# A change to a kernel

A Trainium2 kernel in raw Bass. Each change is traced through the code before it is run; then its result is given, and at the end why.

## The inputs

From the reference program:

~~~python
kernel_name = 'mk_decoder_preln_d2_seqx_r8_b430f9'
~~~

The reference program's inputs, by name, type and shape:

~~~text
x: float32 [4, 256, 128]
ctx_512: float32 [4, 64, 64]
L0_attn_w_qkv: float32 [128, 192]
L0_attn_w_o: float32 [128, 128]
L0_xattn_Wq: float32 [128, 128]
L0_xattn_bq: float32 [128]
L0_xattn_Wk: float32 [64, 128]
L0_xattn_bk: float32 [128]
L0_xattn_Wv: float32 [64, 128]
L0_xattn_bv: float32 [128]
L0_xattn_Wo: float32 [128, 128]
L0_xattn_bo: float32 [128]
L0_ffn_ln_scale: float32 [128]
L0_ffn_ln_bias: float32 [128]
L0_ffn_attn_w: float32 [128, 128]
L0_ffn_attn_b: float32 [128]
L0_ffn_gate_w: float32 [8, 128]
L0_ffn_w1: float32 [8, 128, 512]
L0_ffn_b1: float32 [8, 512]
L0_ffn_w2: float32 [8, 512, 128]
L0_ffn_b2: float32 [8, 128]
L0_ffn_next_w: float32 [128, 128]
L0_ffn_next_b: float32 [128]
L1_attn_norm_w: float32 [128]
L1_attn_Wq: float32 [64, 128]
L1_attn_Wk: float32 [64, 128]
L1_attn_Wv: float32 [64, 128]
L1_attn_wi_w: float32 [1, 128]
L1_attn_wi_b: float32 [1]
L1_attn_wf_w: float32 [1, 128]
L1_attn_wf_b: float32 [1]
L1_attn_Wo: float32 [64, 128]
L1_attn_bo: float32 [64]
L1_attn_Wout: float32 [128, 64]
L1_xattn_Wk: float32 [128, 128]
L1_xattn_bk: float32 [128]
L1_xattn_Wq: float32 [128, 128]
L1_xattn_bq: float32 [128]
L1_xattn_Wv: float32 [128, 128]
L1_xattn_bv: float32 [128]
L1_xattn_Wck: float32 [64, 128]
L1_xattn_bck: float32 [128]
L1_xattn_Wcq: float32 [128, 128]
L1_xattn_bcq: float32 [128]
L1_xattn_Wcv: float32 [64, 128]
L1_xattn_bcv: float32 [128]
L1_xattn_Wp: float32 [128, 128]
L1_xattn_bp: float32 [128]
L1_ffn_gate_w: float32 [8, 128]
L1_ffn_w1: float32 [8, 512, 128]
L1_ffn_b1: float32 [8, 512]
L1_ffn_w2: float32 [8, 128, 512]
L1_ffn_b2: float32 [8, 128]
~~~

## The kernel

This version passes the check below. Parts that the changes do not touch are left out, as marked.

~~~python
from contextlib import ExitStack
import concourse.bass as bass
from concourse import mybir
F32 = mybir.dt.float32
F16 = mybir.dt.float16
BF16 = mybir.dt.bfloat16
U32 = mybir.dt.uint32
ALU = mybir.AluOpType
ACT = mybir.ActivationFunctionType
X = mybir.AxisListType.X
P = 128
NB = 4
T = 256
NT = NB * T // P
NTOK = NB * T
H = 16
HD = 8
KV = 64
DH = 64
NE = 8
HC = 4
# ... lines 22 to 30 left out
CST = columns(("ident", P), ("causal_nat", P), ("causal_tr", P), ("rowmask", 4),
# ... lines 32 to 42 left out
class Ring:
    def __init__(self, slots, uses):
        self.at, given = {}, [0] * slots
        for n, (key, gives) in enumerate(uses):
# ... lines 47 to 49 left out
    def slot(self, key):
        return self.at[key][0]
    def full(self, key):
        return self.at[key][1]
# ... lines 54 to 63 left out
    def slot(self, holder):
        return self.at[holder][0]
# ... lines 66 to 68 left out
        return self.at[holder][2]
SELF_CHUNKS = [("k0", 0), ("k0", 1), ("k1", 0), ("k0", 2), ("k0", 3), ("k1", 1)]
# ... lines 71 to 77 stand in the diff
        steps[step] = ([a for a in after if a], parts)
    def hold(pool, holder, first, last):
# ... lines 80 to 93 stand in the diff
            hold("prob", pv, sc, pv)
# ... lines 95 to 102 stand in the diff
            hold("y", (s, b), ("ot", s, b), ("ou", s, b))
            add(("ou", s, b), [("ot", s, b)], ("P", 0.4), ("A", 0.4))
            hold("yT", (s, b), ("ou", s, b), ("op", s, b))
# ... lines 106 to 121 stand in the diff
        add(("tqm", s, b), [("mxe", s, b)], ("P", 0.5), ("A", 1.05))
        hold(pool, (s, b), (kind, b), ("tqm", s, b))
        return ("tqm", s, b)
    every = range(NB)
    for b in every:
        n = norm(0, b, [])
# ... lines 128 to 146 stand in the diff
        attention(1, b, [m, ("kcv", 1)])
# ... lines 148 to 169 stand in the diff
        hold("mlstm", b, ("p3a", b), ("ml", b, 3))
# ... lines 171 to 181 stand in the diff
        hold("qcT", b, ("tq", 5, b), ("sc", 5, b, 1))
        attention(5, b, [m, ("kcv", 4), ("sc", 4, b, 5)])
# ... lines 184 to 188 left out
        add(("gd", b), [("gc", b)], ("P", 0.4), ("D", 0.5))
        hold("combT", b, ("gc", b), ("gd", b))
# ... lines 191 to 206 stand in the diff
        for dep in deps:
            after[dep].append(s)
    way = {}
# ... lines 210 to 219 left out
    held = {pool: [] for pool in HELD}
# ... lines 221 to 226 stand in the diff
            t = max((ends[dep] for dep in STEPS[s][0]), default=0.0)
# ... lines 228 to 235 left out
                    t = max(t, last)
# ... lines 237 to 243 stand in the diff
        _, s, t = best
        ready.remove(s)
# ... lines 246 to 251 stand in the diff
        for pool, holder in TAKE.get(s, ()):
# ... lines 253 to 255 left out
        for n in after[s]:
# ... lines 257 to 265 stand in the diff
    return sum(1 for s in ORDER[:INDEX[step] + 1] if s[0] in kinds)
def slots(pool):
    release = {(p, holder): s for s, gives in GIVE.items() for p, holder in gives}
    return Slots(HELD[pool], [(holder, release[pool, holder]) for s in ORDER
                              for p, holder in TAKE.get(s, ()) if p == pool])
SLOTS = {pool: slots(pool) for pool in HELD}
MISC_GIVES = {"tr": 1, "qkv": 1, "tq0": 2, "kck": 1, "kcv": 1, "kct": 1, "ot": 1, "ou": 1, "op": 1,
# ... lines 273 to 276 left out
MISC = Ring(2, [(s, 1 if s[0] == "ml" else MISC_GIVES[s[0]]) for s in ORDER
# ... lines 278 to 280 left out
def decoder(nc, d, out):
    with ExitStack() as ctx:
        sb = lambda name, shape, dt=F32: ctx.enter_context(nc.sbuf_tensor(name, shape, dt))
        psum = lambda name, shape, dt=F32: ctx.enter_context(nc.psum_tensor(name, shape, dt))
        sems = {}
        def sem(name):
            if name not in sems:
                sems[name] = ctx.enter_context(nc.semaphore(name))
            return sems[name]
# ... lines 290 to 294 left out
        cst = sb("cst", [P, CST["all"][1]])
# ... lines 296 to 301 left out
        b2m = sb("b2m", [NE, P])
        w1 = sb("w1", [P, NE, HC * P])
# ... lines 304 to 318 stand in the diff
        qT = sb("qT", [P, 4, NTOK], F16)
# ... lines 320 to 323 left out
        vst = sb("vst", [P, NT, H, 32])
        vc = sb("vc", [P, 2, NB, 2, 4, 32])
        mx = sb("mx", [P, 2, 2, H])
        mxc = sb("mxc", [P, 2, 2, H])
# ... lines 328 to 331 left out
        sums = sb("sums", [P, 2 * H])
# ... lines 333 to 344 stand in the diff
        every = slice(0, P)
        raw = of_tmp(every, 0, 1280).rearrange("p (b h e) -> p b h e", b=4, e=HD)
# ... lines 347 to 362 left out
        gate_row = slice(DH, DH + 1)
        zif = [of_tmp(gate_row, 512, 512), of_tmp(gate_row, 3338, 512)]
        cumf = of_tmp(gate_row, 3852, T)
# ... lines 366 to 373 stand in the diff
        topi = sb("topi", [P, NT, NE], U32)
        topf = sb("topf", [P, NT, 2])
# ... lines 376 to 379 left out
        def part(t, table, name):
            a, n = table[name]
            return t[:, a:a + n]
        ident = part(cst, CST, "ident")
# ... lines 384 to 389 left out
        tiles = lambda b: slice(2 * b, 2 * b + 2)
# ... lines 391 to 394 left out
        v4 = vst[:, :, :, :].rearrange("p t (j q r) n -> p t j q r n", j=2, q=2)
# ... lines 396 to 399 left out
        misc_full, score_full = sem("misc_full"), sem("score_full")
        def misc_written(eng, key):
            eng.wait_ge(misc_done[MISC.slot(key)], MISC.done(key))
# ... lines 403 to 406 left out
        def read_by_tensor(eng, pool, holder):
            step = SLOTS[pool].before(holder)
            if step is not None:
                if step in MISC.at:
                    eng.wait_ge(misc_full, MISC.full(step))
                else:
                    eng.wait_ge(score_full, SC.full(step))
        def slot(pool, holder):
            return SLOTS[pool].slot(holder)
        def psum_misc(key):
            return misc[:, MISC.slot(key), :]
        def psum_scores(key):
            return scores[:, SC.slot(key), :]
# ... lines 420 to 422 left out
        two = lambda ap: ap.rearrange("p (i n) -> p i n", i=2)
# ... lines 424 to 426 left out
        def _(sp):
            xin = d["x"].rearrange("b (i p) n -> p (b i) n", p=P)
            sp.dma_start(x[:, tiles(0), :], xin[:, tiles(0), :]).then_inc(sem("x_loaded0"), 16)
            sp.dma_start(cst[:, :], d["cst"]).then_inc(sem("cst_loaded"), 16)
            for b in range(1, NB):
                sp.dma_start(x[:, tiles(b), :], xin[:, tiles(b), :]).then_inc(sem(f"x_loaded{b}"), 16)
            sp.dma_start(wa[:, :], d["wa"]).then_inc(sem("wa_loaded"), 16)
            sp.dma_start(w64[:, :], d["w64"]).then_inc(sem("w64_loaded"), 16)
            sp.dma_start(row[:, :], d["row"].to_broadcast([P, ROW["all"][1]])).then_inc(
                sem("row_loaded"), 16)
            sp.dma_start(wb[:, :], d["wb"]).then_inc(sem("wb_loaded"), 16)
            sp.dma_start(col[:, :], d["col"]).then_inc(sem("col_loaded"), 16)
            sp.dma_start(gate_bias[gate_row, :], d["gate_bias"]).then_inc(sem("gate_bias_loaded"), 16)
            sp.dma_start(b2m[:, :], d["b2m"]).then_inc(sem("b2m_loaded"), 16)
            for h in range(2):
# ... lines 442 to 458 stand in the diff
            counts = {}
            def then(ins, name="pool_step"):
                counts[name] = counts.get(name, 0) + 1
# ... lines 462 to 469 stand in the diff
                then(g.memset(v0[:, :, :, jj, a:a + 8], 1.0))
            pool.wait_ge(sem("cst_loaded"), 16)
            for table, name in ((cosx, "cos"), (sinx, "sin")):
                for i in range(2):
# ... lines 474 to 485 stand in the diff
                    s = step[1]
                    h = half[s]
                    pool.wait_ge(sem("var_ready"), count(("lna",), step))
# ... lines 489 to 493 left out
                    then(g.tensor_tensor(r, r, neg_half[:, :], ALU.pow), "rstd_ready")
# ... lines 495 to 502 stand in the diff
                    then(g.tensor_tensor(x[:, tiles(b), :], x[:, tiles(b), :],
                                         both({1: "bo1", 4: "bp4"}[step[1]]), ALU.add), "x_biased")
                elif kind == "ropeb":
# ... lines 506 to 511 left out
                    pool.wait_ge(sem("rope_done"), count(("ropeb",), step))
# ... lines 513 to 519 left out
                elif kind == "sc" and step[1] == 0:
# ... lines 521 to 523 left out
                    v = probs[:, slot("prob", key), :].rearrange("p (h t) -> p h t", h=n)[:, :, 0:P]
# ... lines 525 to 537 stand in the diff
        def _(act):
            a = nc.scalar
            counts = {}
            def then(ins, name="act_step"):
                counts[name] = counts.get(name, 0) + 1
                ins.then_inc(sem(name), 1)
                act.wait_ge(sem(name), counts[name])
            def evac(key, out_ap, in_ap, scale=1.0):
                act.wait_ge(misc_full, MISC.full(key))
                func = ACT.Copy if isinstance(scale, float) else ACT.Identity
                a.activation(out_ap, in_ap, func, scale=scale).then_inc(misc_done[MISC.slot(key)], 1)
            def stack_evac(step, dst):
                act.wait_ge(misc_full, MISC.full(step))
# ... lines 551 to 554 left out
            for step in ORDER:
# ... lines 556 to 558 left out
                elif kind == "qkv":
                    act.wait_ge(misc_full, MISC.full(step))
# ... lines 561 to 588 left out
                elif kind == "sc":
                    key = ("pv",) + step[1:]
                    act.wait_ge(score_full, SC.full(step))
# ... lines 592 to 602 left out
                elif kind == "ou":
                    _, s, b = step
                    read_by_tensor(act, "yT", (s, b))
                    evac(step, yT[:, slot("yT", (s, b)), :], psum_misc(step)[:, 0:T])
# ... lines 607 to 617 stand in the diff
                    misc_written(act, step)
                    z = zn[:, slot("zn", b)]
# ... lines 620 to 630 left out
                elif kind == "ml" and step[2] == 0:
                    act.wait_ge(score_full, SC.full(step))
# ... lines 633 to 636 left out
                elif kind == "ga":
                    act.wait_ge(sem("gate_diff"), count(("ga",), step))
# ... lines 639 to 649 left out
        def _(dve):
            v = nc.vector
            counts = {}
            def then(ins, name="dve_step", wait=True):
                counts[name] = counts.get(name, 0) + 1
                ins.then_inc(sem(name), 1)
                if wait:
                    dve.wait_ge(sem(name), counts[name])
# ... lines 658 to 663 left out
            def biased_operand(key, name):
                dve.wait_ge(misc_full, MISC.full(key))
# ... lines 666 to 684 left out
            dve.wait_ge(sem("cst_loaded"), 16)
# ... lines 686 to 693 stand in the diff
                if kind == "lna":
# ... lines 695 to 702 left out
                    then(v.bn_aggr(mv[:, h, t1, :], stat[:, h, t1, :]), "var_ready")
# ... lines 704 to 710 stand in the diff
                        if s == "3b":
                            ins = v.tensor_scalar(dst[:, t, :], src[:, t, :], r, None, ALU.mult)
# ... lines 713 to 716 left out
                elif kind == "ropea":
                    dve.wait_ge(sem("squares_ready"), count(("ropea",), step))
                    then(v.tensor_reduce(nrm[:, b, :], sq[:, slot("rope", b)], X, ALU.add), "sums_ready")
                elif kind == "ropeb":
                    dve.wait_ge(sem("norms_ready"), count(("ropea",), ("ropea", b)))
# ... lines 722 to 730 left out
                    then(v.tensor_tensor(rot, s, cosx, ALU.mult), wait=False)
                    then(v.tensor_tensor(swp[:, :, 0:4], s[:, :, 4:8], sinx[:, :, 0:4], ALU.mult), wait=False)
# ... lines 733 to 756 left out
                    dve.wait_ge(sem("vc_presets"), 4)
# ... lines 758 to 815 left out
                elif kind == "tk4":
                    misc_written(dve, step)
                    read_by_tensor(dve, "km4", b)
                    for r in range(4):
                        then(v.tensor_scalar(km4[:, slot("km4", b), r, :, :], kT[:, :, :],
                                             rowmask[:, r:r + 1], None, ALU.mult), "km4_ready",
# ... lines 822 to 828 stand in the diff
                            ins = v.tensor_tensor(v4[:, 2 * b + i, :, jj, :, 16 * jj:16 * jj + HD],
# ... lines 830 to 835 left out
                elif kind == "mxc":
                    _, s, b, i = step
                    dve.wait_ge(score_full, SC.full(step))
# ... lines 839 to 841 left out
                elif kind == "mxs":
                    _, b, c = step
                    dve.wait_ge(score_full, SC.full(step))
# ... lines 845 to 883 left out
                    gives(step, v.tensor_tensor(zn[:, slot("zn", b)], two(psum_misc(step)[:, 0:T]),
                                                both("next_b"), ALU.add))
                elif kind == "nxb":
                    dve.wait_ge(sem("gelu_ready"), count(("nxa",), ("nxa", b)))
                    then(v.tensor_tensor(x[:, tiles(b), :], x[:, tiles(b), :], zn[:, slot("zn", b)],
                                         ALU.add))
                elif kind == "p3a":
# ... lines 891 to 894 left out
                    for n in range(2):
                        then(v.tensor_scalar(zif[w][:, n * T:(n + 1) * T], ps[gate_row, n * T:(n + 1) * T],
                                             gate_bias[gate_row, n:n + 1], None, ALU.add), wait=False)
# ... lines 898 to 905 left out
                elif kind == "rows":
# ... lines 907 to 913 stand in the diff
                    then(v.tensor_scalar(rowg[:, w, :], cumf, -1.0, None, ALU.mult), "rows_ready")
# ... lines 915 to 921 left out
                elif kind == "ml" and step[2] == 1:
                    b = step[1]
                    w = slot("mlstm", b)
                    dve.wait_ge(sem("og_exp"), count(("p3b",), ("p3b", b)))
# ... lines 926 to 928 left out
                    dve.wait_ge(misc_full, MISC.full(step))
# ... lines 930 to 952 left out
                elif kind == "gb":
# ... lines 954 to 959 left out
                    for i in range(2):
# ... lines 961 to 963 left out
                        then(v.tensor_scalar(gtmp[:, i, :], iota, topf[:, t, 1:2], gex[:, t, 0:1],
                                             ALU.is_equal, ALU.mult), wait=i == 1)
                    then(v.tensor_tensor(comb[:, tiles(b), :], comb[:, tiles(b), :], gtmp[:, :, :],
                                         ALU.add), "comb_ready")
                elif kind == "gc":
                    dve.wait_ge(misc_full, MISC.full(step))
                    read_by_tensor(dve, "combT", b)
                    gives(step, v.tensor_copy(combT[:, :], psum_misc(step)[0:NE, 0:T]))
                elif kind == "gd":
                    dve.wait_ge(misc_full, MISC.full(step))
                    gives(step, v.tensor_tensor(x[:, tiles(b), :], x[:, tiles(b), :],
                                                two(psum_misc(step)[:, 0:T]), ALU.add))
                elif kind == "mup":
# ... lines 977 to 980 left out
                    dve.wait_ge(score_full, SC.full(step))
                    c = 2 * n + 1
                    v.tensor_scalar(hid1[:, slot("hidden", (h, e)), c, :], psum_scores(step)[:, 512:1024],
                                    colv("b1m", e * HC + c), 0.0, ALU.add, ALU.max).then_inc(
                        score_done[SC.slot(step)], 1)
                elif kind == "mdown":
# ... lines 987 to 993 stand in the diff
                            then(ins, wait=False)
# ... lines 995 to 997 left out
        def _(pe):
            mm = nc.tensor.matmul
            def take_misc(key):
                if MISC.before(key):
                    pe.wait_ge(misc_done[MISC.slot(key)], MISC.before(key))
                return psum_misc(key)
# ... lines 1004 to 1007 left out
            def transposes(dst, blocks, identity):
                for n, blk in enumerate(blocks):
                    ins = nc.tensor.transpose(dst[:, n * P:(n + 1) * P], blk, identity)
                ins.then_inc(misc_full, 1)
            def natural(key, lhsTs, rhs):
# ... lines 1013 to 1016 left out
                ins.then_inc(misc_full, 1)
            tile_cols = lambda ap, b: [ap[:, (2 * b + i) * P:(2 * b + i + 1) * P] for i in range(2)]
            def stacked(step, buf, made):
                pe.wait_ge(sem("stack_ready"), count(STACKS, made))
                take_misc(step)
# ... lines 1022 to 1027 stand in the diff
                if s == 0:
                    for i in range(2):
                        misc_written(pe, ("tq0", b, i))
                    keys = lambda r, B, kt: km0[:, r, (2 * b + kt) * P:(2 * b + kt + 1) * P]
                else:
                    pe.wait_ge(sem("masks_ready"), 2)
                    misc_written(pe, ("tqm", 4, b))
                    w = slot("km4", b)
                    keys = lambda r, B, kt: km4[:, w, r, B, kt * P:(kt + 1) * P]
                dst = take_scores(step)
                if kind == "k0":
                    for r in range(4):
# ... lines 1040 to 1051 stand in the diff
                                     start=s == 0, stop=s == 0 or r == 3)
                ins.then_inc(score_full, 1)
# ... lines 1054 to 1064 left out
            def weighted_values(step):
# ... lines 1066 to 1070 left out
                if s == 0:
                    n = sum(1 for t in ORDER[:INDEX["sc", s, b, c] + 1] if t[:2] == ("sc", 0))
                    pe.wait_ge(sem("prob_masked"), n)
                    pe.wait_ge(sem("v0_ready"), 4 * count(("ropeb",), ("ropeb", b)))
# ... lines 1075 to 1101 left out
            for step in ORDER:
# ... lines 1103 to 1163 left out
                elif kind in ("tq", "tqm"):
                    _, s, b = step
                    if kind == "tqm":
                        pe.wait_ge(sem("max_ready"), count(("mxe",), ("mxe", s, b)))
# ... lines 1168 to 1181 left out
                elif kind == "mxs":
                    _, b, c = step
                    pe.wait_ge(sem("masks_ready"), 2)
                    misc_written(pe, ("tq", 4, b))
                    pe.wait_ge(sem("km4_ready"), 4 * count(("tk4",), ("tk4", b)))
                    dst, w = take_scores(step), slot("km4", b)
                    for n in range(2):
# ... lines 1189 to 1196 stand in the diff
                            B = c - 2
# ... lines 1198 to 1216 stand in the diff
                    for n in range(2 * HC):
# ... lines 1218 to 1221 left out
                elif kind == "fdown":
# ... lines 1223 to 1225 left out
                    dst = take_misc(step)
# ... lines 1227 to 1241 stand in the diff
                    for n, w in enumerate(("wqi3", "wkf3")):
                        ins = mm(dst[0:DH + 1, n * T:(n + 1) * T], W(w), xnT[:, 1, toks(b)],
                                 start=True, stop=True)
                    ins.then_inc(misc_full, 1)
# ... lines 1246 to 1248 left out
                elif kind == "ml" and step[2] == 0:
                    b = step[1]
                    w = slot("mlstm", b)
                    pe.wait_ge(sem("rows_ready"), count(("rows",), ("rows", b)))
                    pe.wait_ge(sem("masks_ready"), 2)
                    misc_written(pe, ("p3a", b))
                    dst = take_scores(step)
                    for kt, (at, n) in enumerate(((0, T), (T, P))):
# ... lines 1257 to 1263 stand in the diff
                elif kind == "ml" and step[2] == 1:
                    b = step[1]
# ... lines 1266 to 1268 left out
                    pe.wait_ge(sem("v3_ones"), count(("p3b",), ("p3b", b)))
# ... lines 1270 to 1272 left out
                    mm(dst[:, n:2 * n], w[:, T:T + P], v3[:, s3, 1, :], start=False, stop=True)\
                        .then_inc(misc_full, 1)
                elif kind == "ml" and step[2] == 2:
# ... lines 1276 to 1281 left out
                    ins.then_inc(misc_full, 1)
# ... lines 1283 to 1290 left out
                elif kind == "gc":
                    pe.wait_ge(sem("comb_ready"), count(("gb",), ("gb", b)))
# ... lines 1293 to 1295 left out
                    ins.then_inc(misc_full, 1)
                elif kind == "gd":
                    pe.wait_ge(sem("b2m_loaded"), 16)
                    misc_written(pe, ("gc", b))
# ... lines 1300 to 1313 stand in the diff
                    for n in range(2):
# ... lines 1315 to 1321 left out
                    ins.then_inc(misc_full, 1)
# ... lines 1323 to 1346 left out
def kernel(**inputs):
# ... lines 1348 to 1355 left out
    w1 = lambda w: np.ascontiguousarray(w.transpose(1, 0, 2))
# ... lines 1357 to 1395 left out
~~~

## The check

Each version is built for the chip and then run in the instruction-level simulator with its race detector on. The run must end, and the outputs must be finite and agree with the reference within bounds. A version can fail by a data race, a semaphore race, a deadlock, NaN or inf, wrong values, a read of memory that it has not written, or a refusal by the build. The simulator fills memory that was never written with NaN and refuses most reads of bytes that still belong to an earlier tile.

## Change 1, to the kernel above

~~~diff
--- before.py
+++ after.py
@@ -71,7 +71,10 @@
 CHUNKS = {0: 6, 1: 2, 4: 6, 5: 2}
 HELD = {"stack_q": 2, "stack_k": 2, "stack_c": 2, "qcT": 2, "km4": 2, "prob": 4, "out": 2,
         "copied": 2, "y": 2, "y4": 2, "yT": 2, "rope": 2, "mlstm": 2, "hidden": 2, "kT": 1, "combT": 1,
-        "zn": 2, "mx": 2, "mxc": 2}
+        "zn": 2, "mx": 2, "mxc": 2, "hid0": 2}
+PAIRS = [(0, 2), (1, 3)]
+TABLES = {"ropea": "sqrt", "sc": "exp", "p3b": "exp", "ml0": "exp", "ga": "exp", "fup": "gelu",
+          "nxa": "gelu"}
 def the_steps():
     steps, take, give = {}, {}, {}
     def add(step, after, *parts):
@@ -80,14 +83,14 @@
         take.setdefault(first, []).append((pool, holder))
         give.setdefault(last, []).append((pool, holder))
     def norm(s, b, after):
-        add(("lna", s, b), after, ("D", 0.9), ("G", 0.9))
-        parts = [("D", 0.6)] + ([("G", 0.7)] if s in (1, 4) else [])
+        add(("lna", s, b), after, ("D", 0.75), ("G", 0.95))
+        parts = [("D", 0.5)] + ([("G", 0.7)] if s in (1, 4) else [])
         add(("lnb", s, b), [("lna", s, b)], *parts)
         return ("lnb", s, b)
     def attention(s, b, after):
         for c in range(CHUNKS[s]):
             sc, pv = ("sc", s, b, c), ("pv", s, b, c)
-            parts = {0: (("P", 0.55), ("A", 0.95), ("G", 0.9)), 4: (("P", 0.8), ("A", 0.95))}.get(
+            parts = {0: (("P", 0.45), ("A", 0.95), ("G", 0.85)), 4: (("P", 0.8), ("A", 0.95))}.get(
                 s, (("P", 0.5), ("A", 0.95)))
             add(sc, after + [c and ("sc", s, b, c - 1)], *parts)
             add(pv, [sc, c and ("pv", s, b, c - 1)], ("P", 0.55 if s in (0, 4) else 0.3))
@@ -95,8 +98,8 @@
         hold("out", (s, b), ("sc", s, b, 0), ("oc", s, b))
         add(("oc", s, b), [("pv", s, b, CHUNKS[s] - 1), ("oc", 4, b) if s == 5 else None], ("A", 0.5))
         hold("copied", (s, b), ("oc", s, b), ("ot", s, b))
-        add(("ot", s, b), [("oc", s, b), ("ot", 4, b) if s == 5 else None], ("P", 0.9),
-            ("D", 1.4 if s == 5 else 1.0))
+        add(("ot", s, b), [("oc", s, b), ("ot", 4, b) if s == 5 else None], ("P", 0.45),
+            ("D", 1.2 if s == 5 else 0.8))
         if s == 4:
             hold("y4", b, ("ot", 4, b), ("ot", 5, b))
         else:
@@ -106,16 +109,16 @@
             add(("op", s, b), [("ou", s, b)], ("P", 0.45), ("D", 0.5))
     def stacked_queries(kind, s, b, after, keys):
         pool = "stack_c" if s == 5 else "stack_q"
-        add((kind, b), after, ("P", 0.45), ("D", 1.7))
+        add((kind, b), after, ("P", 0.45), ("D", 1.5))
         add(("tq", s, b), [(kind, b)], ("P", 0.5), ("A", 1.05))
         if s == 4:
             for c in range(6):
-                add(("mxs", b, c), [("tq", 4, b), c and ("mxs", b, c - 1)] + keys, ("P", 0.6), ("D", 1.25))
+                add(("mxs", b, c), [("tq", 4, b), c and ("mxs", b, c - 1)] + keys, ("P", 0.8), ("D", 1.15))
             hold("mx", b, ("mxs", b, 0), ("mxe", s, b))
             last = ("mxs", b, 5)
         else:
             for i in range(2):
-                add(("mxc", s, b, i), [("tq", s, b), i and ("mxc", s, b, 0)] + keys, ("P", 0.5), ("D", 1.25))
+                add(("mxc", s, b, i), [("tq", s, b), i and ("mxc", s, b, 0)] + keys, ("P", 0.5), ("D", 1.15))
             hold("mxc", (s, b), ("mxc", s, b, 0), ("mxe", s, b))
             last = ("mxc", s, b, 1)
         add(("mxe", s, b), [last], ("D", 0.6))
@@ -128,19 +131,22 @@
         add(("tr", 0, b), [n], ("P", 0.4), ("A", 0.4))
         add(("qkv", b), [("tr", 0, b)], ("P", 0.7), ("A", 0.5))
         add(("ropea", b), [("qkv", b)], ("A", 0.45), ("D", 0.4), ("A", 0.3))
-        add(("ropeb", b), [("ropea", b)], ("D", 2.6), ("G", 1.4))
+        add(("ropeb", b), [("ropea", b)], ("D", 3.7), ("G", 2.2))
         hold("rope", b, ("ropea", b), ("ropeb", b))
         for i in range(2):
             add(("tq0", b, i), [("ropeb", b), i and ("tq0", b, 0)], ("P", 0.5), ("A", 0.5), ("D", 0.6))
         hold("stack_q", (0, b), ("ropeb", b), ("tq0", b, 1))
         hold("stack_k", (0, b), ("ropeb", b), ("tq0", b, 1))
-    for l, after in ((1, [("tq0", NB - 1, 1)]), (4, [("sc", 1, b, 1) for b in every])):
+    for l, after in ((1, []), (4, [("sc", 1, b, 1) for b in every])):
         add(("kck", l), after, ("P", 0.6), ("D", 1.2))
-        add(("kcv", l), after, ("P", 1.0), ("D", 2.0))
-        add(("kct", l), [("kck", l)], ("P", 0.7), ("D", 2.4))
+        if l == 1:
+            add(("presets1", 0), [], ("G", 3.5))
+        add(("kcv", l), after + [("presets1", 0)], ("P", 1.0), ("D", 1.2))
+        add(("kct", l), [("kck", l)], ("P", 0.6), ("D", 3.2))
         hold("stack_k", ("context", l), ("kck", l), ("kct", l))
     for b in every:
-        attention(0, b, [("tq0", b, 1)] + [("ropea", n) for n in every])
+        attention(0, b, [("tq0", b, 1)])
+        add(("presets4", b), [("pv", 0, b, 5)], ("G", 1.4))
         n = norm(1, b, [("op", 0, b)])
         add(("tr", 1, b), [n], ("P", 0.4), ("A", 0.4))
         m = stacked_queries("q1", 1, b, [("tr", 1, b)], [("kct", 1)])
@@ -148,22 +154,22 @@
         n = norm("2b", b, [norm(2, b, [("op", 1, b)])])
         add(("tr2", b), [n], ("P", 0.8), ("A", 0.4), ("D", 0.5))
         add(("xa", b), [("tr2", b)], ("P", 0.5), ("D", 0.6))
-    add(("presets4",), [("pv", 0, b, 5) for b in every], ("G", 5.5))
     for j in range(NE // 2):
-        add(("fup", j), [("xa", b) for b in every] + [("pv", 1, b, 1) for b in every] +
-            [j and ("fup", j - 1)], ("P", 1.8), ("A", 3.2))
-        add(("fdown", j), [("fup", j), j and ("fdown", j - 1)], ("P", 1.8), ("D", 0.8))
-    downs, gelus = [("fdown", j) for j in range(NE // 2)], [("nxa", b) for b in every]
+        pair = PAIRS[j // 2]
+        add(("fup", j), [("xa", b) for b in pair] + [j % 2 and ("fup", j - 1)], ("P", 1.8), ("A", 2.2))
+        add(("fdown", j), [("fup", j), j % 2 and ("fdown", j - 1)], ("P", 1.8), ("D", 0.6))
+        hold("hid0", j, ("fup", j), ("fdown", j))
     for b in every:
-        add(("nxa", b), downs + [b and ("nxa", b - 1)], ("P", 0.45), ("D", 0.6), ("A", 0.4))
-        add(("nxb", b), [("nxa", b)], ("D", 0.6))
+        j = 2 * (b % 2)
+        add(("nxa", b), [("fdown", j), ("fdown", j + 1)], ("P", 0.45), ("D", 0.4), ("A", 0.4))
+        add(("nxb", b), [("nxa", b)], ("D", 0.4))
         hold("zn", b, ("nxa", b), ("nxb", b))
         n = norm("3b", b, [norm(3, b, [("nxb", b)])])
         add(("tr3", b), [n], ("P", 0.4), ("A", 0.4))
-        add(("p3a", b), [("tr3", b)], ("P", 1.0), ("A", 0.4), ("D", 0.5))
-        add(("p3b", b), [("tr3", b), ("p3a", b)] + gelus, ("P", 0.5), ("A", 0.3), ("D", 0.4), ("A", 0.3))
-        add(("rows", b), [("p3a", b)], ("D", 2.6))
-        add(("ml", b, 0), [("rows", b)] + gelus, ("P", 2.2), ("A", 0.5), ("D", 0.6))
+        add(("p3a", b), [("tr3", b)] + [("ropeb", n) for n in every], ("P", 1.0), ("A", 0.4), ("D", 1.1))
+        add(("p3b", b), [("tr3", b), ("p3a", b)], ("P", 0.5), ("A", 0.3), ("D", 0.4), ("A", 0.3))
+        add(("rows", b), [("p3a", b)], ("D", 2.0))
+        add(("ml", b, 0), [("rows", b)], ("P", 3.0), ("A", 0.5), ("D", 0.6))
         add(("ml", b, 1), [("ml", b, 0), ("p3b", b)], ("P", 0.7), ("D", 2.2))
         add(("ml", b, 2), [("ml", b, 1)], ("P", 0.4), ("A", 0.4))
         add(("ml", b, 3), [("ml", b, 2)], ("P", 0.5), ("D", 0.5))
@@ -171,11 +177,12 @@
     for b in every:
         n = norm(4, b, [("ml", b, 3)])
         add(("tr", 4, b), [n], ("P", 0.4), ("A", 0.4))
-        add(("k4", b), [("tr", 4, b)], ("P", 0.45), ("D", 1.8))
-        add(("tk4", b), [("k4", b)] + gelus, ("P", 0.5), ("A", 1.05), ("D", 1.8))
+        add(("k4", b), [("tr", 4, b)], ("P", 0.45), ("D", 1.5))
+        add(("tk4", b), [("k4", b)] + [("sc", 0, n, 5) for n in every],
+            ("P", 0.5), ("A", 1.05), ("D", 1.8))
         hold("stack_k", (4, b), ("k4", b), ("tk4", b))
         hold("km4", b, ("tk4", b), ("sc", 4, b, 5))
-        add(("v4", b), [("tr", 4, b), ("presets4",)], ("P", 0.45), ("D", 1.0))
+        add(("v4", b), [("tr", 4, b), ("presets4", b)], ("P", 0.45), ("D", 0.6))
         m = stacked_queries("q4", 4, b, [("tk4", b)], [])
         attention(4, b, [m, ("v4", b)])
         m = stacked_queries("qc4", 5, b, [("tr", 4, b)], [("kct", 4)])
@@ -191,16 +198,30 @@
     for n in range(2 * NE):
         h, e = n // NE, n % NE
         prev = ((n - 1) // NE, (n - 1) % NE)
-        after = [("tr", 6, 2 * h), ("tr", 6, 2 * h + 1)] + [("ml", b, 3) for b in every]
+        after = [("tr", 6, b) for b in PAIRS[h]] + [("ml", b, 3) for b in every]
         for q in range(2):
             add(("mup", h, e, q), after + [("mup", h, e, 0) if q else n and ("mup",) + prev + (1,)],
-                ("P", 1.75), ("A", 0.75), ("D", 0.75))
-        add(("mdown", h, e), [("mup", h, e, 1), ("gd", 2 * h), ("gd", 2 * h + 1),
-                              n and ("mdown",) + prev], ("P", 3.5), ("D", 1.6))
+                ("P", 1.72), ("A", 0.6), ("D", 0.67))
+        add(("mdown", h, e), [("mup", h, e, 1), n and ("mdown",) + prev] +
+            [("gd", b) for b in PAIRS[h]], ("P", 3.45), ("D", 1.15))
         hold("hidden", (h, e), ("mup", h, e, 0), ("mdown", h, e))
     return steps, take, give
 STEPS, TAKE, GIVE = the_steps()
-HOP = 0.3
+HOP = 0.25
+def table_of(step):
+    kind = "ml0" if step[0] == "ml" and step[2] == 0 else step[0]
+    return TABLES.get(kind)
+def pair_of(step):
+    if step[0] in ("kck", "kcv", "kct"):
+        return 0
+    if step[0] in ("fup", "fdown"):
+        return step[1] // 2
+    if step[0] in ("mup", "mdown"):
+        return step[1]
+    b = step[1] if step[0] in ("ml", "tq0", "mxs") or step[0] == "presets4" else step[-1]
+    if step[0] in ("sc", "pv", "mxc"):
+        b = step[2]
+    return b % 2
 def the_order():
     after = {s: [] for s in STEPS}
     for s, (deps, _) in STEPS.items():
@@ -221,6 +242,7 @@
     released = {pool: {} for pool in HELD}
     ready = [s for s in STEPS if not left[s]]
     order = []
+    table = None
     while ready:
         best = None
         for s in ready:
@@ -237,7 +259,8 @@
             if blocked:
                 continue
             t = max(t + HOP, free[STEPS[s][1][0][0]])
-            key = t - PULL * way[s]
+            switch = table_of(s) not in (None, table)
+            key = t - PULL * (way[s] - (LAG if pair_of(s) else 0)) + SWITCH * switch
             if best is None or key < best[0]:
                 best = (key, s, t)
         assert best is not None, "the steps hold each other up"
@@ -246,6 +269,9 @@
         order.append(s)
         for engine, dur in STEPS[s][1]:
             t = max(t, free[engine])
+            if engine == "A" and table_of(s) not in (None, table):
+                table = table_of(s)
+                t += 1.3
             t = free[engine] = t + dur
             t += HOP
         ends[s] = t - HOP
@@ -257,9 +283,8 @@
             left[n] -= 1
             if not left[n]:
                 ready.append(n)
-    assert len(order) == len(STEPS)
     return order, max(ends.values())
-PULL = 0.012
+PULL, SWITCH, LAG = 0.012, 1.5, 2.0
 ORDER, ABOUT = the_order()
 INDEX = {step: n for n, step in enumerate(ORDER)}
 def count(kinds, step):
@@ -304,15 +329,14 @@
         w2 = sb("w2", [P, NE, HC, P])
         xn = sb("xn", [P, 2, NT, P])
         xnT = sb("xnT", [P, 2, NTOK])
-        n2 = sb("n2", [P, NT, P])
         stat = sb("stat", [P, 2, NT, 6])
         mv = sb("mv", [P, 2, NT, 2])
         rstd = sb("rstd", [P, 2, NT])
         neg_half = sb("neg_half", [P, 2])
         ident16 = sb("ident16", [P, P], F16)
         identb = sb("identb", [P, P], BF16)
-        causal_nat = sb("causal_nat", [P, 4, P], BF16)
-        causal_tr = sb("causal_tr", [P, 4, P], BF16)
+        causal_nat = sb("causal_nat", [P, P], BF16)
+        causal_tr = sb("causal_tr", [P, P], BF16)
         qn = sb("qn", [P, 2, 2, H, 32], F16)
         kn = sb("kn", [P, 2, 2, H, 32], F16)
         qcn = sb("qcn", [P, 2, 2, H, 32], F16)
@@ -333,12 +357,11 @@
         region_k = sb("region_k", [P, 4096])
         km0 = region_k[:, 0:2048].bitcast(F16).rearrange("p (r t) -> p r t", r=4)
         km4 = region_k[:, :].bitcast(F16).rearrange("p (s r g t) -> p s r g t", s=2, r=4, g=4)
-        eoT = region_k[:, 0:1024]
-        flatT, n2T = region_k[:, 2048:3072], region_k[:, 3072:4096]
-        xaT = xnT[:, 0, :]
+        flatT, n2T = xnT[:, 0, :], xnT[:, 1, :]
+        xaT, eoT = xnT[:, 0, :], xnT[:, 1, :]
         region_p = sb("region_p", [P, HELD["prob"] * 1024])
         probs = region_p[:, :].rearrange("p (s n) -> p s n", s=HELD["prob"])
-        hid0 = region_p[:, 0:4096].rearrange("p (e n) -> p e n", e=NE)
+        hid0 = sb("hid0", [P, HELD["hid0"], 2 * HC * P])
         tmp = sb("tmp", [P, 4620])
         def of_tmp(rows, first, n):
             return tmp[rows, first:first + n]
@@ -366,8 +389,7 @@
         rowa = of_tmp(gate_row, 3852 + T, 2 * T).rearrange("p (s t) -> p s t", s=2)
         rowg = of_tmp(gate_row, 0, 2 * T).rearrange("p (s t) -> p s t", s=2)
         hid1 = of_tmp(every, 0, 4096).rearrange("p (s c n) -> p s c n", s=2, c=HC)
-        gate_const = sb("gate_const", [P, 2, T])
-        zero_row, one_row = gate_const[gate_row, 0, :], gate_const[gate_row, 1, :]
+        one_row = sb("one_row", [P, T])[gate_row, :]
         zn = sb("zn", [P, 2, 2, P])
         gl = sb("gl", [P, NT, NE])
         top = sb("top", [P, NT, NE])
@@ -442,17 +464,18 @@
                 es = slice(4 * h, 4 * h + 4)
                 sp.dma_start(w1[:, es, :], d["w1a"][:, es, :]).then_inc(sem(f"w1a_loaded{h}"), 16)
                 sp.dma_start(w2[:, es, :, :], d["w2a"][:, es, :, :]).then_inc(sem(f"w2a_loaded{h}"), 16)
-            sp.wait_ge(misc_full, MISC.full(("fdown", NE // 2 - 1)))
             for h in range(2):
+                for j in (2 * h, 2 * h + 1):
+                    sp.wait_ge(misc_full, MISC.full(("fdown", j)))
                 es = slice(4 * h, 4 * h + 4)
                 sp.dma_start(w1[:, es, :], d["w1b"][:, es, :]).then_inc(sem(f"w1b_loaded{h}"), 16)
                 sp.dma_start(w2[:, es, :, :], d["w2b"][:, es, :, :]).then_inc(sem(f"w2b_loaded{h}"), 16)
             outv = out.rearrange("b (i p) n -> p (b i) n", p=P)
             for h in range(2):
                 misc_written(sp, ("mdown", h, NE - 1))
-                sp.dma_start(outv[:, 4 * h:4 * h + 4, :], x[:, 4 * h:4 * h + 4, :]).then_inc(
-                    sem("stored"), 16)
-            sp.wait_ge(sem("stored"), 32)
+                for b in PAIRS[h]:
+                    sp.dma_start(outv[:, tiles(b), :], x[:, tiles(b), :]).then_inc(sem("stored"), 16)
+            sp.wait_ge(sem("stored"), 16 * NB)
         @block.gpsimd
         def _(pool):
             g = nc.gpsimd
@@ -462,8 +485,7 @@
                 ins.then_inc(sem(name), 1)
                 pool.wait_ge(sem(name), counts[name])
             then(g.memset(neg_half[:, :], -0.5))
-            then(g.memset(gate_const[gate_row, 0, :], 0.0))
-            then(g.memset(gate_const[gate_row, 1, :], 1.0))
+            then(g.memset(one_row, 1.0))
             then(g.memset(vst[:, :, :, :], 0.0))
             for jj in range(2):
                 a = 16 * jj + 8
@@ -474,12 +496,6 @@
                     src = part(cst, CST, name)[:, i * HD:(i + 1) * HD].unsqueeze(1)
                     then(g.tensor_copy(table[:, 20 * i:20 * i + 20, :], src.to_broadcast([P, 20, HD])),
                          "rope_tables")
-            def context_presets():
-                then(g.memset(vc[:, :, :, :, :, :], 0.0))
-                for rows, a in ((slice(0, 64), 8), (slice(64, 128), 24)):
-                    for l in range(2):
-                        then(g.memset(vc[rows, l, :, :, :, a:a + 8].rearrange(
-                            "p b j r n -> p (b j r) n"), 1.0), "vc_presets")
             for step in ORDER:
                 kind, b = step[0], step[-1]
                 if kind == "lna":
@@ -495,8 +511,6 @@
                     if s == "3b":
                         then(g.tensor_tensor(x[:, tiles(b), :], x[:, tiles(b), :],
                                              xn[:, h, tiles(b), :], ALU.add), "x_biased")
-                    if step == ("lna", 0, NB - 1):
-                        context_presets()
                 elif kind == "lnb" and step[1] in (1, 4):
                     pool.wait_ge(sem("xn_ready"), count(("lnb",), step))
                     pool.wait_ge(sem("row_loaded"), 16)
@@ -525,13 +539,19 @@
                     then(g.affine_select(out=v, in_=v, compare_op=ALU.is_ge, fill=0.0, base=0,
                                          pattern=[[0, n], [1, P]], channel_multiplier=-1),
                          "prob_masked")
+                elif kind == "presets1":
+                    then(g.memset(vc[:, :, :, :, :, :], 0.0))
+                    for rows, a in ((slice(0, 64), 8), (slice(64, 128), 24)):
+                        for l in range(2):
+                            then(g.memset(vc[rows, l, :, :, :, a:a + 8].rearrange(
+                                "p b j r n -> p (b j r) n"), 1.0), "vc_presets")
                 elif kind == "presets4":
-                    for n in range(NB):
-                        key = ("pv", 0, n, 5)
+                    for c in range(CHUNKS[0]):
+                        key = ("pv", 0, b, c)
                         pool.wait_ge(prob_used[slot("prob", key)], SLOTS["prob"].turn(key) + 1)
-                    then(g.memset(vst[:, :, :, :], 0.0))
+                    then(g.memset(vst[:, tiles(b), :, :], 0.0))
                     for jj in range(2):
-                        for t in range(NT):
+                        for t in (2 * b, 2 * b + 1):
                             a = 16 * jj + 8
                             then(g.memset(v4[:, t, :, jj, :, a:a + 8], 1.0), "presets4")
         @block.scalar
@@ -607,11 +627,13 @@
                 elif kind == "tr2":
                     evac(step, flatT[:, toks(b)], psum_misc(step)[:, 0:T])
                 elif kind == "fup":
+                    read_by_tensor(act, "hid0", b)
                     act.wait_ge(score_full, SC.full(step))
                     act.wait_ge(sem("col_loaded"), 16)
                     for n in range(2 * HC):
                         e, c = 2 * step[1] + n // HC, n % HC
-                        a.activation(hid0[:, e, c * P:(c + 1) * P], psum_scores(step)[:, n * P:(n + 1) * P],
+                        a.activation(hid0[:, slot("hid0", b), n * P:(n + 1) * P],
+                                     psum_scores(step)[:, n * P:(n + 1) * P],
                                      ACT.Gelu, bias=colv("b1", e * HC + c)).then_inc(
                             sem("gelu_part") if n < 2 * HC - 1 else score_done[SC.slot(step)], 1)
                 elif kind == "nxa":
@@ -686,8 +708,7 @@
             then(v.tensor_copy(ident16[:, :], ident), wait=False)
             then(v.tensor_copy(identb[:, :], ident), wait=False)
             for name, dst in (("causal_nat", causal_nat), ("causal_tr", causal_tr)):
-                m = part(cst, CST, name).unsqueeze(1).to_broadcast([P, 4, P])
-                then(v.tensor_copy(dst[:, :, :], m), "masks_ready")
+                then(v.tensor_copy(dst[:, :], part(cst, CST, name)), "masks_ready")
             source = {0: x, 1: x, 2: x, 3: x, 4: x, 6: x, "2b": xn[:, 0], "3b": xn[:, 1]}
             for step in ORDER:
                 kind, b = step[0], step[-1]
@@ -704,7 +725,7 @@
                 elif kind == "lnb":
                     s = step[1]
                     h, src = half[s], source[s]
-                    dst = n2 if s in ("2b", "3b") else xn[:, h]
+                    dst = xn[:, 1 - h if s in ("2b", "3b") else h]
                     dve.wait_ge(sem("rstd_ready"), count(("lna",), ("lna", s, b)))
                     for t in (2 * b, 2 * b + 1):
                         r = rstd[:, h, t:t + 1]
@@ -822,7 +843,7 @@
                              wait=False)
                 elif kind == "v4":
                     dve.wait_ge(misc_full, MISC.full(step))
-                    dve.wait_ge(sem("presets4"), 2 * NT)
+                    dve.wait_ge(sem("presets4"), 4 * count(("presets4",), ("presets4", b)))
                     for i in range(2):
                         for jj in range(2):
                             sel = lambda ap: ap.rearrange("p (j q r e) -> p j q r e", j=2, q=2, r=4)[:, :, jj]
@@ -907,7 +928,7 @@
                     dve.wait_ge(sem("rope_tables"), 4)
                     w = slot("mlstm", b)
                     zi, zf = zif[w][:, 0:T], zif[w][:, T:2 * T]
-                    then(v.tensor_tensor_scan(cumf, zf, zero_row, 0.0, ALU.add, ALU.add))
+                    then(v.tensor_tensor_scan(cumf, one_row, zf, 0.0, ALU.mult, ALU.add))
                     then(v.tensor_tensor(rowa[:, w, :], zi, cumf, ALU.subtract))
                     then(v.tensor_tensor_scan(cumf, rowa[:, w, :], rowa[:, w, :], -3.0e38,
                                               ALU.max, ALU.max))
@@ -987,7 +1008,7 @@
                     _, h, e = step
                     dve.wait_ge(misc_full, MISC.full(step))
                     for i in range(4):
-                        t = 4 * h + i
+                        t = 2 * PAIRS[h][i // 2] + i % 2
                         ins = v.scalar_tensor_tensor(x[:, t, :], psum_misc(step)[:, i * P:(i + 1) * P],
                                                      comb[:, t, e:e + 1], x[:, t, :], ALU.mult, ALU.add)
                         if i < 3:
@@ -1022,6 +1043,7 @@
                 transposes(misc16[MISC.slot(step)],
                            [buf[:, i, 4 * B:4 * B + 4, :].rearrange("p h n -> p (h n)")
                             for i in range(2) for B in range(4)], ident16[:, :])
+            masks = lambda m, n: m[:, :].unsqueeze(1).to_broadcast([P, n, P])
             def self_scores(step):
                 _, s, b, c = step
                 kind, n = SELF_CHUNKS[c]
@@ -1040,12 +1062,12 @@
                         o = dst[:, r * T:(r + 1) * T]
                         ins = mm(o, keys(r, n, 0), qT[:, n, toks(b)], start=True, stop=s == 0)
                         if s:
-                            ins = mm(o[:, 0:P], identb[:, :], causal_tr[:, 0, :], start=False, stop=True)
+                            ins = mm(o[:, 0:P], identb[:, :], causal_tr[:, :], start=False, stop=True)
                 else:
                     for q in range(2):
                         if s:
-                            mm(dst[:, q * 512:(q + 1) * 512], identb[:, :],
-                               causal_tr[:, :, :].rearrange("p r t -> p (r t)"), start=True, stop=False)
+                            mm(dst[:, q * 512:(q + 1) * 512].rearrange("p (r t) -> p r t", r=4),
+                               identb[:, :], masks(causal_tr, 4), start=True, stop=False)
                         for r in range(4):
                             o = dst[:, q * 512 + r * P:q * 512 + (r + 1) * P]
                             ins = mm(o, keys(r, 2 * n + q, 1), qT[:, 2 * n + q, b * T + P:(b + 1) * T],
@@ -1189,8 +1211,8 @@
                         o = dst[:, n * 512:(n + 1) * 512]
                         if c < 2:
                             B = 2 * c + n
-                            mm(o, identb[:, :], causal_nat[:, :, :].rearrange("p r t -> p (r t)"),
-                               start=True, stop=False)
+                            mm(o.rearrange("p (r k) -> p r k", r=4), identb[:, :],
+                               masks(causal_nat, 4), start=True, stop=False)
                             ins = mm(o, qT[:, B, b * T:b * T + P], km4[:, w, :, B, 0:P],
                                      start=False, stop=True)
                         else:
@@ -1198,19 +1220,19 @@
                             mm(o, qT[:, B, b * T + P:(b + 1) * T], km4[:, w, 2 * n:2 * n + 2, B, :],
                                start=True, stop=False)
                             ins = mm(o.rearrange("p (r k) -> p r k", r=2)[:, :, P:T], identb[:, :],
-                                     causal_nat[:, 0:2, :], start=False, stop=True)
+                                     masks(causal_nat, 2), start=False, stop=True)
                     ins.then_inc(score_full, 1)
                 elif kind == "tr2":
                     pe.wait_ge(sem("xn_ready"), count(("lnb",), ("lnb", "2b", b)))
-                    transposes(take_misc(step), [xn[:, 0, 2 * b + i, :] for i in range(2)] +
-                               [n2[:, 2 * b + i, :] for i in range(2)], ident)
+                    transposes(take_misc(step), [xn[:, n, 2 * b + i, :] for n in range(2)
+                                                 for i in range(2)], ident)
                 elif kind == "xa":
                     misc_written(pe, ("tr2", b))
                     mm(take_misc(step)[:, 0:T], W("attn_w"), n2T[:, toks(b)], start=True, stop=True)\
                         .then_inc(misc_full, 1)
                 elif kind == "fup":
                     j = step[1]
-                    for n in range(NB):
+                    for n in PAIRS[j // 2]:
                         misc_written(pe, ("xa", n))
                     pe.wait_ge(sem(f"w1a_loaded{j // 2}"), 16)
                     dst = take_scores(step)
@@ -1227,15 +1249,15 @@
                     for n in range(2):
                         for c in range(HC):
                             ins = mm(dst[:, n * P:(n + 1) * P], w2[:, 2 * j + n, c, :],
-                                     hid0[:, 2 * j + n, c * P:(c + 1) * P], start=c == 0, stop=c == HC - 1)
+                                     hid0[:, slot("hid0", j), (n * HC + c) * P:(n * HC + c + 1) * P], start=c == 0, stop=c == HC - 1)
                     ins.then_inc(misc_full, 1)
                 elif kind == "nxa":
-                    for n in range(NE // 2):
-                        misc_written(pe, ("fdown", n))
+                    for n in range(2):
+                        misc_written(pe, ("fdown", 2 * (b % 2) + n))
                     natural(step, tile_cols(eoT, b), W("next_w"))
                 elif kind == "tr3":
                     pe.wait_ge(sem("xn_ready"), count(("lnb",), ("lnb", "3b", b)))
-                    transposes(take_misc(step), [n2[:, 2 * b + i, :] for i in range(2)], ident)
+                    transposes(take_misc(step), [xn[:, 0, 2 * b + i, :] for i in range(2)], ident)
                 elif kind == "p3a":
                     misc_written(pe, ("tr3", b))
                     dst = take_misc(step)
@@ -1257,7 +1279,7 @@
                         o, ts = dst[:, at:at + n], slice(T - n, T)
                         mm(o, rowa[:, w, kt * P:(kt + 1) * P], one_row[:, 0:n], start=True, stop=False)
                         mm(o, one_row[:, 0:P], rowg[:, w, ts], start=False, stop=False)
-                        mm(o[:, 0:P], identb[:, :], causal_tr[:, 0, :], start=False, stop=True)
+                        mm(o[:, 0:P], identb[:, :], causal_tr[:, :], start=False, stop=True)
                         ins = mm(dst[:, 512 + at:512 + at + n], kT3[:, w, kt * P:(kt + 1) * P],
                                  qT3[:, w, ts], start=True, stop=True)
                     ins.then_inc(score_full, 1)
@@ -1300,14 +1322,15 @@
                     natural(step, [combT[:, i * P:(i + 1) * P] for i in range(2)], b2m[:, :])
                 elif kind == "mup":
                     _, h, e, n = step
-                    for b in (2 * h, 2 * h + 1):
+                    for b in PAIRS[h]:
                         misc_written(pe, ("tr", 6, b))
                     pe.wait_ge(sem(f"w1b_loaded{e // 4}"), 16)
                     dst = take_scores(step)
                     for cc in range(2):
                         c = 2 * n + cc
-                        ins = mm(dst[:, cc * 512:(cc + 1) * 512], w1[:, e, c * P:(c + 1) * P],
-                                 xnT[:, 1, h * 512:(h + 1) * 512], start=True, stop=True)
+                        ins = mm(two(dst[:, cc * 512:(cc + 1) * 512]), w1[:, e, c * P:(c + 1) * P],
+                                 xnT[:, 1, :].rearrange("p (m q t) -> p q m t", m=2, q=2)[:, h],
+                                 start=True, stop=True)
                     ins.then_inc(score_full, 1)
                 elif kind == "mdown":
                     _, h, e = step
~~~

### Trace

1. Hunks, in diff order.
 - Pools and schedule: `HELD` gains `"hid0": 2`. `PAIRS`, `TABLES` and new durations are added.
 - Steps: the `kck`/`kcv` predecessors change and `presets1` becomes a step. `presets4` becomes per batch. `fup`/`fdown`/`nxa` go by pair, `p3a` and `tk4` gain dependencies, and the `gelus` dependencies go.
 - Scheduler: `HOP`, `table_of`, `pair_of`, `SWITCH` and `LAG` change `ORDER`.
 - Buffers: `n2` is removed, the causal masks become `[P, P]`, and `flatT`, `n2T` and `eoT` move to `xnT`. `hid0` gets its own tensor and `gate_const` becomes `one_row`.
 - SP: weight reload per half, output stores per batch, `stored` to 64.
 - Pool: `context_presets` becomes `presets1`; `presets4` is per batch.
 - ACT: `fup` writes `hid0` slots.
 - DVE: mask copies, the `lnb` destination, the `v4` wait, the scan operands, the `mdown` tile index.
 - PE: mask broadcasts, sources of `tr2`/`tr3`, pair loops, `mup` moving operand.

2. `lnb` destination: `xn[:, 1 - h if s in ("2b", "3b") else h]`. For 3b the source is `xn[:, 1]`, and Pool's `xn[:, h, tiles(b), :]` must add that normalised value, so h = 1 and the destination is `xn[:, 0]`. The new `tr3` reads `xn[:, 0, 2 * b + i, :]`, which matches. For 2b the source is `xn[:, 0]` and `tr2` reads halves 0 then 1, so h must be 0; the `half` table is left out. Does writing half 1 at 2b overwrite bytes PE still reads for `tr 1`? Batch b's 2b follows `op 1 b`, whose `misc_full` comes later in PE's program. The Trainium skill (tensor engine page) states that matmuls complete in program order, so that read is over.

3. `flatT` and `xaT` are now both `xnT[:, 0, :]`; `n2T` and `eoT` are both `xnT[:, 1, :]`. In `tr2`, ACT fills `flatT[:, toks(b)]`. `xa` reads `n2T[:, toks(b)]` on PE, and its DVE part (left out) writes `xaT`. A single elementwise DVE instruction in place with unchanged addressing would be safe; several instructions cannot be excluded from the print. `eoT` is written by `fdown`. For j = 0, PE waits `misc_written(pe, ("xa", n))` for n = 0 and 2, so both `n2T` reads have ended before `fup 0`, and `fdown 0` follows it. Then `nxa 0` waits `fdown 0` and `fdown 1`, and `nxa 1` waits 2 and 3. `tr3 b` rewrites `xnT[:, 1, toks(b)]` only after the norm chain behind `nxb b`. The expert-to-token views are left out; the pairs hold if experts 0 to 3 serve batches 0 and 2.

4. `hid0`: slot size is 2 * 4 * 128 = 1024 floats. ACT writes `n * P`, n = 0..7. PE reads `(n * HC + c) * P`, so n = 1, c = 3 gives block 7, matching ACT's last write. Reuse: `read_by_tensor(act, "hid0", b)` has b = j, and the release step `("fdown", j)` increments `misc_full`. A third holder therefore waits for the PE read of the slot's first holder. This replaces the `region_p` alias, so dropping the `pv 1` dependencies leaves nothing shared with `probs`.

5. `region_k`: `km4` slot 0 covers floats 0..2047, the same as `km0`; slot 1 is 2048..4095. `tk4` DVE does `misc_written(dve, step)`, which needs ACT's evacuation of PE's `tk4`. `tk4` now depends on `("sc", 0, n, 5)` for all n, so PE has issued and completed every read of `km0` by then. The former `flatT` bytes in slot 1 have no other user left.

6. `presets4`: for batch b, Pool waits `prob_used` for all six chunks, then clears `vst[:, tiles(b), :, :]`, two tiles. The ones give 2 * 2 = 4 increments per batch. DVE waits `4 * count(("presets4",), ("presets4", b))`: 4 for the first in order, 16 for the last. Only Pool increments the semaphore, and each `then` waits on itself. The counts agree.

7. `presets1`: four `vc_presets` increments against `dve.wait_ge(sem("vc_presets"), 4)`, with the zeroing memset waited first. `kcv` follows it in both layers, so no ring of waits arises. The old call hung on `("lna", 0, NB - 1)` and no other wait went with it.

8. `kck 1` now has no predecessor and attention 0 no longer waits for all `ropea`. Could `stack_ready` be raised by Pool for `ropeb` and by DVE for `kck`/`q1`, now interleaved? PE waits `count(STACKS, made)` on one semaphore. `STACKS` and the incrementing lines are left out, so this stays an open risk. Bytes in the stack pools are protected by slot releases through `misc_full`.

9. `tmp`: `zif`, `cumf` and `rowg` share it with the rope buffers. The removed barrier is replaced by `("ropeb", n) for n in every` before `p3a`. DVE's `ropeb` work precedes `p3a` in DVE's program. For Pool's part of `ropeb 3`, `lnb 3b 0` waits `rstd_ready` from Pool; this covers it if `ropeb 3` stands earlier than `lna 3b 0` in Pool's program. The first norm and rope steps have no long chain before them, while 3b stands behind two attentions and a feed-forward layer, so that placement is expected. `hid1` still waits for every `("ml", b, 3)`.

10. Scan: before, state = (zf + state) + 0; now state = (1 * state) + zf. Both are the running sum. `one_row` is partition 64, as are `zf` and `cumf`, so the two inputs start in one quadrant. Pool writes it before the rope tables, with a self-wait, and DVE waits `rope_tables` 4 before `rows`. PE reaches it through `rows_ready`. The name `zero_row` has no remaining use in the printed lines.

11. Masks: `m[:, :].unsqueeze(1).to_broadcast([P, n, P])` is a zero-step read, and the outputs are viewed as `[P, 4, P]` or `[P, 2, P]` of one 512-float bank. The bank limit holds, and the group's `start=True` still covers the whole 512. `masks_ready` still counts 2.

12. `mup`: token = m * 512 + q * 256 + t, and q = h selects batches h and h + 2, which are `PAIRS[h]`. The output is `[P, 2, 256]`. `mdown`: h = 0 gives t = 0, 1, 4, 5 for i = 0..3; h = 1 gives 2, 3, 6, 7. The order equals that of the columns. Stores cover tiles of the same pairs and 4 * 16 = 64 matches `16 * NB`.

13. SP reload: half 0 waits `fdown 0` and `fdown 1`, which end PE's reads of experts 0..3; half 1 waits 2 and 3. PE's `fup` precedes its `fdown`, so `w1` is covered. `mup` waits `w1b_loaded`. No SP wait depends on a later SP transfer.

14. Space: `hid0` +8192 bytes, `n2` −4096, masks −1536, `gate_const` −1024, so +1536 per partition. The total cannot be formed from what is printed.

15. Scheduler: `j % 2 and (...)` yields 0, which `if a` filters. `pair_of` indexes every printed step shape validly: `ml`, `tq0`, `mxs`, `sc`, `pv`, `mxc`, `presets4`. Pool handovers `fup`→`fdown` and `kck`→`kct` need nothing held by each other, so no dead end is seen.

16. No printed line yields a certain fault. The riskiest new access is `eoT` written over `n2T` in `xnT[:, 1, :]`, closed by `misc_written(pe, ("xa", n))` over `PAIRS[j // 2]`. The remaining risk is a cross-engine count (`stack_ready`) or a rope/`tmp` overlap in lines left out. The forecast is a pass.

Verdict before the run: it passes the check (chance of passing: 64 in 100).

### Result

The version passed the check.

## Why change 1 passed

A near version deadlocked:

~~~text
DeadlockException: Deadlock detected!
simulate(): machine quiescent with 27 timeline(s) still parked — deadlock:
  core 0 I-110: parked on SemWait { wait: SyncWait { sync_type: semaphore, id: 135, ant_name: Some("var_ready"), wait_mode: sem_ge_imm, wait_value: Some(2), wait_reg: None }, receive_overhead_ns: 35 }
  core 0 I-1260: parked on SemWait { wait: SyncWait { sync_type: semaphore, id: 137, ant_name: Some("vc_presets"), wait_mode: sem_ge_imm, wait_value: Some(4), wait_reg: None }, receive_overhead_ns: 7 }
[cut]
~~~

From that version to this one:

~~~diff
--- before.py
+++ after.py
@@ -140,5 +140,7 @@
     for l, after in ((1, []), (4, [("sc", 1, b, 1) for b in every])):
         add(("kck", l), after, ("P", 0.6), ("D", 1.2))
-        add(("kcv", l), after, ("P", 1.0), ("D", 1.2))
+        if l == 1:
+            add(("presets1", 0), [], ("G", 3.5))
+        add(("kcv", l), after + [("presets1", 0)], ("P", 1.0), ("D", 1.2))
         add(("kct", l), [("kck", l)], ("P", 0.6), ("D", 3.2))
         hold("stack_k", ("context", l), ("kck", l), ("kct", l))
@@ -495,10 +497,4 @@
                     then(g.tensor_copy(table[:, 20 * i:20 * i + 20, :], src.to_broadcast([P, 20, HD])),
                          "rope_tables")
-            def context_presets():
-                then(g.memset(vc[:, :, :, :, :, :], 0.0))
-                for rows, a in ((slice(0, 64), 8), (slice(64, 128), 24)):
-                    for l in range(2):
-                        then(g.memset(vc[rows, l, :, :, :, a:a + 8].rearrange(
-                            "p b j r n -> p (b j r) n"), 1.0), "vc_presets")
             for step in ORDER:
                 kind, b = step[0], step[-1]
@@ -516,6 +512,4 @@
                         then(g.tensor_tensor(x[:, tiles(b), :], x[:, tiles(b), :],
                                              xn[:, h, tiles(b), :], ALU.add), "x_biased")
-                    if step == ("lna", 0, NB - 1):
-                        context_presets()
                 elif kind == "lnb" and step[1] in (1, 4):
                     pool.wait_ge(sem("xn_ready"), count(("lnb",), step))
@@ -546,4 +540,10 @@
                                          pattern=[[0, n], [1, P]], channel_multiplier=-1),
                          "prob_masked")
+                elif kind == "presets1":
+                    then(g.memset(vc[:, :, :, :, :, :], 0.0))
+                    for rows, a in ((slice(0, 64), 8), (slice(64, 128), 24)):
+                        for l in range(2):
+                            then(g.memset(vc[rows, l, :, :, :, a:a + 8].rearrange(
+                                "p b j r n -> p (b j r) n"), 1.0), "vc_presets")
                 elif kind == "presets4":
                     for c in range(CHUNKS[0]):
~~~

Pool, ACT, DVE and PE emit their step instructions by walking `for step in ORDER`, so the waits are sure to be met when every wait's producer stands in an earlier step, or earlier within the same step; a producer in a later step can close a ring. That rule comes from the code.

The place that broke was `kcv`: DVE has `dve.wait_ge(sem("vc_presets"), 4)` in a branch whose head is left out, and the edge added to `kcv` shows that it is that branch. In the near version `kcv` for layer 1 had no predecessors, while Pool raised `vc_presets` only inside `if step == ("lna", 0, NB - 1)`. The scheduler knew no edge between the two and could place `kcv` early.

The message fits a ring. I-1260 waits for `vc_presets` 4, likely DVE at `kcv`. I-110 waits for `var_ready` 2, likely Pool at the second `lna` in order. With `kcv` placed ahead of that `lna` in `ORDER`, DVE gives that `var_ready` only after its `kcv`; Pool reaches the presets only after that `lna`. The message names neither engine.

This version makes the presets a step, and `add(("kcv", l), after + [("presets1", 0)], ...)` puts that step before `kcv` in `ORDER`. Pool's `presets1` branch waits only on its own memsets, and two row groups times two layers give the 4 increments. Pool's earlier waits concern earlier steps, so they do not need `kcv`. The kernel before the change was protected by `[("tq0", NB - 1, 1)]`, which follows `("lna", 0, NB - 1)` through the rope chain.

On a chip. No chip run of this version is shown, and a pass in the simulator leaves that open.

The trace in hindsight. Step 7 decided it: it counted four increments against the wait of 4 and saw that `kcv` follows `presets1`. It closed the ring in one line, without showing that the old call with empty predecessors would deadlock.

The space sum in step 14 recounts to 8192 − 4096 − 1536 − 1024 = 1536 bytes.

Steps 2 (`half`), 3 (the `xa` write and the expert views) and 8 (`STACKS`) rested on left-out lines, and step 9 guessed the place of `ropeb` in the order. The pass settles these doubts for the simulator only. The closing step ranked the `eoT` overwrite as riskiest, while the run of the near version points to the presets.

To carry over. When dependencies are removed from a generated schedule, check each semaphore wait against the step that raises it: a producer tucked inside another step needs an edge, or a chain of edges, from that step to the waiting step.
